# A change to a kernel

A Trainium2 kernel in raw Bass. Each change is traced through the code before it is run; then its result is given, and at the end why.

## The inputs

From the reference program:

~~~python
kernel_name = 'mk_gps_d1_gnn_r32_1caf4e'
~~~

The reference program's inputs, by name, type and shape:

~~~text
x: float32 [3125, 256]
src: int32 [50000]
dst: int32 [50000]
edge_attr_128: float32 [50000, 128]
L0_gnn_W_edge: float32 [128, 256]
L0_gnn_b_edge: float32 [256]
L0_gnn_W1: float32 [256, 256]
L0_gnn_b1: float32 [256]
L0_gnn_W2: float32 [256, 256]
L0_gnn_b2: float32 [256]
L0_gnn_eps: float32 []
L0_gnn_gamma: float32 [256]
L0_gnn_beta: float32 [256]
L0_mix_Wq: float32 [256, 256]
L0_mix_Wkv: float32 [512, 256]
L0_mix_Wproj: float32 [256, 256]
L0_mix_bproj: float32 [256]
L0_ffn_Wr: float32 [256, 8]
L0_ffn_br: float32 [8]
L0_ffn_ln_g: float32 [8, 256]
L0_ffn_ln_b: float32 [8, 256]
L0_ffn_W1: float32 [8, 256, 1024]
L0_ffn_b1: float32 [8, 1024]
L0_ffn_W2: float32 [8, 1024, 256]
L0_ffn_b2: float32 [8, 256]
~~~

## The kernel

This version passes the check below. Parts that the changes do not touch are left out, as marked.

~~~python
import concourse.bass as bass
from concourse import mybir
from contextlib import ExitStack
F32 = mybir.dt.float32
F32R = mybir.dt.float32r
I32 = mybir.dt.int32
ALU = mybir.AluOpType
ACT = mybir.ActivationFunctionType
AX = mybir.AxisListType
PE = mybir.EngineType.PE
DVE = mybir.EngineType.DVE
ACT_ENGINE = mybir.EngineType.Activation
POOL = mybir.EngineType.Pool
P = 128
NODES, DIM = 3125, 256
EDGES, EDGE_DIM = 50000, 128
EXPERTS, HIDDEN = 8, 1024
HEAD_DIM = 32
HALVES = DIM // P
TILE = 125
TILES = NODES // TILE
CHUNK_TILES = 5
CHUNKS = TILES // CHUNK_TILES
GT = 6
GROUP = GT * P
GROUPS = -(-EDGES // GROUP)
# ... lines 27 to 32 left out
WINDOW = P
# ... lines 34 to 36 left out
NODES_PAD = COLS * COL_CHUNKS
# ... lines 38 to 44 left out
W_PIECE = 512
RAWS = 3
# ... lines 47 to 53 stand in the diff
DMA_ROWS = 112
assert GROUPS % 2 == 0 and SLOTS <= LIST and YS == TOKS and MAIN % TOKS == 0 and MAIN % 2 == 0 and CHUNKS % 2 == 1 and 2 * (TILES + COL_CHUNKS) + 2 == GROUPS == SPLITS + 2
class Chain:
    def __init__(self, eng, sem, base=0):
        self.eng, self.sem, self.base, self.n = eng, sem, base, 0
# ... lines 59 to 62 left out
def build(nc, a, out):
    with ExitStack() as ctx:
        def sb(name, shape, dt=F32):
            return ctx.enter_context(nc.sbuf_tensor(name, shape, dt))
        def sem(name):
            return ctx.enter_context(nc.semaphore(name))
        node_table = nc.dram_tensor("node_table", [NODES, DIM], F32).ap()
# ... lines 70 to 75 left out
        qT = sb("qT", [P, HALVES, NODES_PAD])
        xs = sb("xs", [P, TILES, DIM])
        work_offset = next_offset()
        work = sb("work", [P, 9216])
        wts_offset = next_offset()
        wts = sb("wts", [P, 10752])
        def view(t, lo, *dims):
            n = 1
            for d in dims:
                n *= d
            v = t[:, lo:lo + n]
            if len(dims) == 2:
                v = v.rearrange("p (a b) -> p a b", b=dims[1])
            if len(dims) == 3:
                v = v.rearrange("p (a b c) -> p a b c", b=dims[1], c=dims[2])
            return v
        ea = view(work, 0, 2, GT, EDGE_DIM)
        xg_work = view(work, 1536, 2, GT, DIM)
# ... lines 94 to 101 stand in the diff
        xnT = view(work, 5120, 4 * CHUNK_TILES, TILE).rearrange("p (u t h) c -> p u t h c", u=2, h=HALVES)
        ob = view(work, 6400, 2, 2 * CHUNK_TILES, P)
        oa = view(work, 0, 2, 2 * CHUNK_TILES, P)
        rt = view(work, 0, 6, TILES, EXPERTS)
        oh = work[:, 5120:5120 + 4 * CHUNK_TILES * LIST].rearrange("p (u s t c) -> p u s t c", u=2, s=2, t=CHUNK_TILES)
        tok = view(work, 0, TOKS, DIM)
# ... lines 108 to 121 left out
        agg = view(wts, 5120, DIM)
        early = wts[:, 5376:]
        dst_i = early[0:GROUPS, 0:GROUP].bitcast(I32)
        dst_f = early[0:GROUPS, 768:768 + GROUP]
# ... lines 126 to 131 stand in the diff
        srcT = sb("srcT", [P, GROUPS, GT], I32)
        idx_cur = sb("idx_cur", [P, GT], I32)
        base_row = sb("base_row", [1, P], I32)
        miss_i = sb("miss_i", [1, 1], I32)
        gstat = sb("gstat", [GROUPS, 4])
        w_edge = sb("w_edge", [P, DIM])
        eaT = sb("eaT", [P, 2, GT, P])
        w1 = sb("w1", [P, HALVES, DIM])
        w2 = sb("w2", [P, HALVES, DIM])
        wqT = sb("wqT", [P, HALVES, DIM])
# ... lines 142 to 147 stand in the diff
        B1, B2, GAMMA, BETA, BPROJ = range(5)
        eps1 = sb("eps1", [P, 1])
        tiny = sb("tiny", [P, 1])
        ln_g = sb("ln_g", [P, EXPERTS, HALVES])
        ln_b = sb("ln_b", [P, EXPERTS, HALVES])
        iota_i = sb("iota_i", [P, P], I32)
        iota_f = sb("iota_f", [P, P])
        part_i = sb("part_i", [P, 1], I32)
        part_f = sb("part_f", [P, 1])
        ident = sb("ident", [P, P])
        below = sb("below", [P, P])
        ones = sb("ones", [P, P])
# ... lines 160 to 166 stand in the diff
        eq = sb("eq", [P, HALVES, TILE])
        rq = sb("rq", [P, HALVES, TILE])
# ... lines 169 to 181 left out
        tokid = sb("tokid", [P, TILES])
        tokid_i = sb("tokid_i", [P, TILES], I32)
# ... lines 184 to 188 left out
        first_i = sb("first_i", [1, EXPERTS], I32)
        more_i = sb("more_i", [1, 1], I32)
        tokc = sb("tokc", [P, TOKS], I32)
        rowc = sb("rowc", [P, 2], I32)
        banks = ctx.enter_context(nc.psum_tensor("banks", [P, 8 * 512], F32))
# ... lines 194 to 202 stand in the diff
        pool_passed = sem("pool_passed")
        consts_made = sem("consts_made")
# ... lines 205 to 207 left out
        var_ready = sem("var_ready")
        sd_ready = sem("sd_ready")
# ... lines 210 to 216 stand in the diff
        ids_T = sem("ids_T")
        ids_used = sem("ids_used")
        tables_ready = sem("tables_ready")
        wT_ready = sem("wT_ready")
        wT_copied = sem("wT_copied")
# ... lines 222 to 226 left out
        eaT_ps = sem("eaT_ps")
# ... lines 228 to 231 left out
        onehot_ready = sem("onehot_ready")
        agg_ready = sem("agg_ready")
# ... lines 234 to 240 stand in the diff
        mx_k = sem("mx_k")
        mx_q = sem("mx_q")
        mx_q_out = sem("mx_q_out")
# ... lines 244 to 327 left out
        def node_rows(dram, sbuf, c):
            d = dram[bass.ds(c * CHUNK_TILES * TILE, CHUNK_TILES * TILE), :].rearrange("(t p) d -> p t d", p=TILE)
            return [(d[0:DMA_ROWS], sbuf[0:DMA_ROWS]), (d[DMA_ROWS:TILE], sbuf[DMA_ROWS:TILE])]
# ... lines 331 to 344 left out
        def transpose_edges(pe, n, r, u, fresh=False):
            pe.wait_ge(ea_in[u], 16 * (r + 1))
            if not fresh:
                pe.wait_ge(eaT_ready, n)
            for j in range(GT):
                last = nc.tensor.transpose(bank[j // 3][:, (j % 3) * P:(j % 3 + 1) * P], ea[:, u, j], ident[:])
            return last
# ... lines 352 to 381 left out
        def copy_edges(act, n, u, fresh, alone=0):
# ... lines 383 to 385 left out
            nc.scalar.copy(eaT[:, u].rearrange("p (b k) c -> p b (k c)", b=2), eaT_out).then_inc(eaT_ready, 1)
# ... lines 387 to 395 left out
        def add_nodes(dve, n, r, b, u):
            for q in range(PAIRS):
                dve.wait_ge(e_ready, PAIRS * n + q + 1)
                dve.wait_ge(xg_in[b][q], 32 * (r + 1))
                nc.vector.tensor_tensor(msg[:, u, 2 * q:2 * q + 2],
                                        bank[2 + q][:].rearrange("p (k c) -> p k c", k=2),
                                        xg[b][:, 2 * q:2 * q + 2], ALU.add).then_inc(sums_done, 1)
        def add_window(dve, n, start, mixed, fresh=False):
# ... lines 404 to 406 left out
            dve.wait_ge(mx_h, mixed)
            w = hT[:, :, bass.ds(start, WINDOW)]
            nc.vector.tensor_tensor(w, bank[5][:, DIM:2 * DIM].rearrange("p (h c) -> p h c", h=HALVES),
                                    w, ALU.add).then_inc(agg_read, 1)
        def mixed_by(n):
            return min(TILES, n // 2 + 1)
# ... lines 413 to 428 left out
        def store_split(sp, i):
            e, lo = i // W_PIECES, i % W_PIECES * W_PIECE
            sp.wait_ge(raw_low, i + 1)
            sp.dma_start(split_table[e, :, lo:lo + W_PIECE], raw_hi[i % RAWS][:].bitcast(F32)).then_inc(split_stored[i % RAWS], 16)
            sp.dma_start(split_table[e, :, W_COLS + lo:W_COLS + lo + W_PIECE], raw_lo[i % RAWS][:].bitcast(F32)).then_inc(split_stored[i % RAWS], 16)
        def round_high(act, i):
# ... lines 435 to 437 left out
            nc.scalar.copy(raw_hi[i % RAWS][:], raw[i % RAWS]).then_inc(raw_high, 1)
# ... lines 439 to 446 left out
        def load_biases(sp, e):
            sp.dma_start(bias[:, e % 2, 0:HIDDEN], a["L0_ffn_b1"][e].partition_broadcast(P)).then_inc(bias_in[e % 2], 16)
            sp.dma_start(bias[:, e % 2, HIDDEN:HIDDEN + DIM], a["L0_ffn_b2"][e].partition_broadcast(P)).then_inc(bias_in[e % 2], 16)
        @block.sync
        def _(sp):
            def load_x(c):
                for d, s in node_rows(a["x"], xs[:, c * CHUNK_TILES:(c + 1) * CHUNK_TILES], c):
                    sp.dma_start(s, d).then_inc(x_in[c], 16)
            load_x(0)
            sp.wait_ge(ids_memset, 2)
            for name, t in (("dst", dst_i), ("src", src_i)):
                v = a[name]
                full = (GROUPS - 1) * GROUP
                sp.dma_start(t[0:GROUPS - 1], v[0:full].rearrange("(g e) -> g e", e=GROUP)).then_inc(ids_in, 16)
                sp.dma_start(t[GROUPS - 1:GROUPS, 0:TAIL], v[full:EDGES].unsqueeze(0)).then_inc(ids_in, 16)
            for c in range(1, CHUNKS):
# ... lines 463 to 490 stand in the diff
                    load_raw(sp, n - 3)
                c = n - 2 * TILES - 1
                if 0 <= c < CHUNKS:
                    for d, s in node_rows(a["x"], xs[:, c * CHUNK_TILES:(c + 1) * CHUNK_TILES], c):
                        sp.dma_start(s, d).then_inc(x_again, 16)
            load_tail(sp, GROUPS - 1, 1, 0)
            for i in range(GROUPS - 4, SPLITS):
# ... lines 498 to 504 stand in the diff
                    n0 = (w + 1) * GROUPS
                    with sp.Fori(0, GROUPS - 1) as g:
# ... lines 507 to 525 left out
            sp.wait_ge(y_sum, CHUNKS)
# ... lines 527 to 530 left out
            for e in range(EXPERTS):
                if e == 1:
                    sp.wait_ge(x1_stats, CHUNKS)
                    sp.wait_ge(tk_ready, CHUNKS)
                    sp.wait_ge(x1_stored, 32 * CHUNKS)
# ... lines 536 to 553 left out
        def _(pool):
            step = Chain(pool, pool_chain)
            nc.gpsimd.iota(iota_i[:], pattern=[[1, P]], base=0, channel_multiplier=0).then_inc(consts_made, 1)
            nc.gpsimd.iota(part_i[:], pattern=[[1, 1]], base=0, channel_multiplier=1).then_inc(consts_made, 1)
            nc.gpsimd.iota(tokid_i[:], pattern=[[TILE, TILES]], base=0, channel_multiplier=1).then_inc(consts_made, 1)
            step(nc.gpsimd.memset(ident[:], 0.0))
            nc.gpsimd.affine_select(out=ident[:], in_=ident[:], compare_op=ALU.not_equal, fill=1.0, base=0,
                                    pattern=[[-1, P]], channel_multiplier=1).then_inc(consts_made, 1)
            nc.gpsimd.memset(ones[:], 1.0).then_inc(consts_made, 1)
            step(nc.gpsimd.memset(below[:], 1.0))
            nc.gpsimd.affine_select(out=below[:], in_=below[:], compare_op=ALU.is_gt, fill=0.0, base=0,
                                    pattern=[[1, P]], channel_multiplier=-1).then_inc(consts_made, 1)
            step(nc.gpsimd.memset(blocks[:], 0.0))
# ... lines 567 to 587 stand in the diff
                if n >= NB:
                    pool.wait_ge(sums_done, PAIRS * (n - NB + 1))
                for j in range(GT):
# ... lines 591 to 596 stand in the diff
                    with pool.Fori(0, GROUPS) as g:
                        m = w * GROUPS + g
# ... lines 599 to 611 left out
            def add_attention(c, u):
                pool.wait_ge(y_relu, 2 * c + 2)
                nc.gpsimd.tensor_tensor(y_cur[:, u], y_cur[:, u], qT[:, :, bass.ds(c * (CHUNK_TILES * TILE), CHUNK_TILES * TILE)],
                                        ALU.add).then_inc(y_sum, 1)
            for c in range(CHUNKS):
                add_attention(c, c % 2)
            def weigh_slots(c, u, fresh):
                if not fresh:
                    pool.wait_ge(list_step, c - 1)
                ts_ = bass.ds(c * CHUNK_TILES, CHUNK_TILES)
# ... lines 622 to 630 left out
            for u in range(2):
                pool.wait_ge(tk_stored[u], 32 * ((CHUNKS + 1 - u) // 2))
            pool.wait_ge(x1_stored, 32 * CHUNKS)
# ... lines 634 to 644 left out
            def put(j, u, b, fresh=False):
# ... lines 646 to 651 left out
                pool.indirect_dma_start(out=out, out_offset=bass.IndirectOffsetOnAxis(ap=rowc[:, u:u + 1], axis=0),
                                        in_=ys[:, b], in_offset=None, bounds_check=NODES - 1, oob_is_err=False,
                                        compute_op=ALU.add).then_inc(acc_in, 16)
# ... lines 655 to 671 left out
                    put(MAIN + k, k % 2, k)
            with pool.Else():
# ... lines 674 to 726 stand in the diff
                for h in range(HALVES):
                    last = nc.tensor.matmul(bank[7][:, h * (P + 2):h * (P + 2) + P + 1], k_t[0:TILE, h * P:(h + 1) * P],
# ... lines 729 to 731 left out
            def context_transpose():
                pe.wait_ge(ctx_masked, 4)
                pe.wait_ge(mx_q_out, 2 * TILES)
# ... lines 735 to 754 left out
            def attn_out(c):
# ... lines 756 to 759 left out
                for o in range(HALVES):
                    for h in range(HALVES):
                        last = nc.tensor.matmul(bank[6 + o][:, 0:COLS], attn_w[:, h, o * P:(o + 1) * P], qn[:, h],
# ... lines 763 to 768 stand in the diff
                if n + 1 < GROUPS:
                    transpose_group(n + 1)
# ... lines 771 to 791 left out
            with pe.If(again > 0):
# ... lines 793 to 797 left out
                with pe.Fori(0, WINDOWS) as w:
                    with pe.Fori(0, GROUPS) as g:
                        n = (w + 1) * GROUPS + g
                        transpose_edges(pe, n, n - GROUPS + GROUPS // 2, 0).then_inc(eaT_ps, 1)
# ... lines 802 to 968 left out
        def _(act):
            loads = [
                (w_natural[:, 0:2], a["L0_mix_Wq"].rearrange("(r p) c -> p r c", p=P)),
                (w_natural[:, 2:6], a["L0_mix_Wkv"].rearrange("(r p) c -> p r c", p=P)),
                (w_natural[:, 6:8], a["L0_mix_Wproj"].rearrange("(r p) c -> p r c", p=P)),
# ... lines 974 to 1003 stand in the diff
                    act.wait_ge(mx_k, t)
                    act.wait_ge(mx_ctx, t)
                nc.scalar.activation(ek[0:TILE], bank[6][0:TILE, 0:DIM], ACT.Exp).then_inc(mx_kv_out, 1)
                nc.scalar.activation(rk[0:TILE], bank[6][0:TILE, 0:DIM], ACT.Relu).then_inc(mx_kv_out, 1)
                nc.scalar.copy(v_t[0:TILE, :, 0:P], bank[6][0:TILE, DIM:2 * DIM].rearrange("p (h c) -> p h c", h=HALVES)
                               ).then_inc(mx_kv_out, 1)
            def mix_q(t):
                act.wait_ge(mx_q, t + 1)
                if t >= 1:
                    act.wait_ge(mx_qT, t)
                nc.scalar.activation(eq[:], by_half(bank[6]), ACT.Exp).then_inc(mx_q_out, 1)
                nc.scalar.activation(rq[:], by_half(bank[6]), ACT.Relu).then_inc(mx_q_out, 1)
# ... lines 1016 to 1019 left out
            def copy_attn_w():
                act.wait_ge(aw_ps, 1)
                nc.scalar.copy(attn_w[:], bank[7][:].rearrange("p (h c) -> p h c", h=2)).then_inc(aw_ready, 1)
# ... lines 1023 to 1029 left out
            def attn_bias(c):
                for o in range(HALVES):
                    act.wait_ge(ao_ps, 2 * c + o + 1)
                    nc.scalar.activation(qT[:, o, c * COLS:(c + 1) * COLS], bank[6 + o][:, 0:COLS], ACT.Identity,
# ... lines 1034 to 1041 stand in the diff
                    copy_group(n + 1)
                if 1 <= n <= 2 * TILES:
                    if n % 2 == 1:
                        mix_kv(n // 2)
# ... lines 1046 to 1051 stand in the diff
                if n > DEN0 and (n - DEN0 - 1) % 2 == 0 and (n - DEN0 - 1) // 2 < COL_CHUNKS:
                    attn_den((n - DEN0 - 1) // 2)
# ... lines 1054 to 1096 left out
            nc.scalar.activation(bns[:, 1], bns[:, 0], ACT.Sqrt).then_inc(bn_sd, 1)
# ... lines 1098 to 1104 left out
            def normalise(c, r, u, fresh):
                ts_ = bass.ds(c * CHUNK_TILES, CHUNK_TILES)
                act.wait_ge(l2_var, c + 1)
                nc.scalar.activation(ln[0:TILE, 6:8, ts_], ln[0:TILE, 2:4, ts_], ACT.Sqrt).then_inc(l2_sd, 1)
# ... lines 1109 to 1138 left out
            act.wait_ge(tk_ready, CHUNKS)
# ... lines 1140 to 1152 left out
            def slot_high(j, u, fresh):
# ... lines 1154 to 1156 left out
                nc.scalar.copy(xeT_hi[:, u], xeT[:, u]).then_inc(xe_hi, 1)
# ... lines 1158 to 1189 left out
        def _(dve):
            step = Chain(dve, dve_chain)
            def moments_to_ln(chain, t, n):
                s = st[0:TILE, bass.ds(t, n)].rearrange("p t s -> p s t")
                L = ln[0:TILE, :, bass.ds(t, n)]
                chain(nc.vector.tensor_tensor(L[:, 0], s[:, 1], s[:, 4], ALU.subtract))
                chain(nc.vector.tensor_tensor(L[:, 1], s[:, 1], s[:, 4], ALU.add))
                chain(nc.vector.tensor_tensor(L[:, 0], L[:, 0], L[:, 0], ALU.mult))
                chain(nc.vector.tensor_tensor(L[:, 2], s[:, 2], s[:, 5], ALU.add))
                chain(nc.vector.scalar_tensor_tensor(out=L[:, 2], in0=L[:, 2], scalar=4.0 / DIM, in1=L[:, 0],
                                                     op0=ALU.mult, op1=ALU.add))
# ... lines 1201 to 1264 stand in the diff
                if t >= 1:
                    dve.wait_ge(mx_ctx, t)
                nc.vector.scalar_tensor_tensor(out=k_t[0:TILE], in0=ek[0:TILE], scalar=1.0, in1=rk[0:TILE],
                                               op0=ALU.min, op1=ALU.add).then_inc(mx_k, 1)
            def mix_q(t):
                dve.wait_ge(mx_q_out, 2 * t + 2)
                nc.vector.scalar_tensor_tensor(out=qT[:, :, t * TILE:(t + 1) * TILE], in0=eq[:], scalar=1.0, in1=rq[:],
                                               op0=ALU.min, op1=ALU.add).then_inc(mx_qT, 1)
            def mask_context():
                dve.wait_ge(mx_ctx, TILES)
                for h in range(HALVES):
                    c = bank[7][:, h * (P + 2):h * (P + 2) + P + 1]
                    nc.vector.tensor_tensor(ctx_m[:, h], c[:, 0:P], blocks[:], ALU.mult).then_inc(ctx_masked, 1)
                    nc.vector.tensor_scalar(ksum_m[:, h], blocks[:], c[:, P:P + 1], None, ALU.mult
                                            ).then_inc(ctx_masked, 1)
            def attn_inverse(c, k):
# ... lines 1281 to 1283 left out
                nc.vector.reciprocal(d, d).then_inc(den_inv, 1)
            def attn_norm(c):
# ... lines 1286 to 1288 left out
                nc.vector.scalar_tensor_tensor(out=qn, in0=dinv[:, c % 2], scalar=1e6,
                                               in1=qT[:, :, c * COLS:(c + 1) * COLS],
                                               op0=ALU.min, op1=ALU.mult).then_inc(qn_ready, 1)
# ... lines 1292 to 1327 left out
            with dve.If(again > 0):
                nc.vector.tensor_scalar(rel, rel, float(WINDOW), None, ALU.is_ge).then_inc(pass_tables, 1)
                dve.wait_ge(pass_tables, 1)
                nc.vector.scalar_tensor_tensor(out=rel, in0=dst_f, scalar=float(4 * FAR), in1=rel,
                                               op0=ALU.add, op1=ALU.mult).then_inc(pass_tables, 1)
                dve.wait_ge(pass_tables, 2)
                nc.vector.tensor_scalar(rel, rel, float(4 * FAR), None, ALU.subtract).then_inc(pass_tables, 1)
# ... lines 1335 to 1338 left out
                with dve.Fori(0, WINDOWS) as w:
# ... lines 1340 to 1346 left out
                    nc.vector.tensor_scalar(relT[:], relT[:], float(WINDOW), None, ALU.subtract).then_inc(pass_done, 1)
# ... lines 1348 to 1363 left out
            nc.vector.tensor_scalar(bns[:, 0], mv[:, :, 1], LN_EPS, None, ALU.add).then_inc(bn_var, 1)
            dve.wait_ge(bn_sd, 1)
            step(nc.vector.reciprocal(bns[:, 1], bns[:, 1]))
            step(nc.vector.tensor_tensor(bns[:, 2], bns[:, 1], cvec[:, GAMMA], ALU.mult))
            step(nc.vector.tensor_tensor(bns[:, 0], bns[:, 2], mv[:, :, 0], ALU.mult))
            nc.vector.tensor_tensor(bns[:, 3], cvec[:, BETA], bns[:, 0], ALU.subtract).then_inc(bn_ready, 1)
            dve.wait_ge(x_again, 32 * CHUNKS)
            def residual(c):
                dve.wait_ge(y_T, c + 1)
                for b, m in enumerate((2, 2, 1)):
                    rows = xs[0:TILE, bass.ds(c * CHUNK_TILES + 2 * b, m)]
                    nc.vector.tensor_tensor(rows, bank[b][0:TILE, 0:m * DIM].rearrange("p (m d) -> p m d", m=m), rows,
                                            ALU.add).then_inc(x1_ready, 1)
# ... lines 1377 to 1383 left out
            def norm_of_rows(c):
                chain = Chain(dve, l2_chain, c * L2_STEPS)
                ts_ = bass.ds(c * CHUNK_TILES, CHUNK_TILES)
# ... lines 1387 to 1391 left out
                nc.vector.tensor_scalar(L[3], L[3], LN_EPS, None, ALU.add).then_inc(l2_var, 1)
# ... lines 1393 to 1395 left out
                nc.vector.scalar_tensor_tensor(out=L[5], in0=L[1], scalar=-0.5, in1=L[4],
                                               op0=ALU.mult, op1=ALU.mult).then_inc(l2_ready, 1)
                assert chain.n == L2_STEPS
            def scale_logits(c):
                dve.wait_ge(tk_lg, c + 1)
                back = ln[0:TILE, 7, bass.ds(c * CHUNK_TILES, CHUNK_TILES)].unsqueeze(2).to_broadcast([TILE, CHUNK_TILES, EXPERTS])
                nc.vector.tensor_tensor(logits[0:TILE, bass.ds(c * CHUNK_TILES, CHUNK_TILES)],
                                        bank[(7, 3)[c % 2]][0:TILE, 0:CHUNK_TILES * EXPERTS].rearrange("p (t e) -> p t e", e=EXPERTS),
                                        back, ALU.mult).then_inc(tk_scaled, 1)
# ... lines 1405 to 1416 left out
            dve.wait_ge(tk_scaled, CHUNKS)
# ... lines 1418 to 1431 left out
            nc.vector.tensor_tensor(R[:, 2], R[:, 0], R[:, 1], ALU.add).then_inc(cnt_ready, 1)
# ... lines 1433 to 1444 left out
            X = ex[0:TILE]
# ... lines 1446 to 1463 left out
            def mark_slots(c, u, fresh):
# ... lines 1465 to 1467 left out
                ts_ = bass.ds(c * CHUNK_TILES, CHUNK_TILES)
# ... lines 1469 to 1574 left out
~~~

## The check

Each version is built for the chip and then run in the instruction-level simulator with its race detector on. The run must end, and the outputs must be finite and agree with the reference within bounds. A version can fail by a data race, a semaphore race, a deadlock, NaN or inf, wrong values, a read of memory that it has not written, or a refusal by the build. The simulator fills memory that was never written with NaN and refuses most reads of bytes that still belong to an earlier tile. The race detector takes semaphore waits and drains, with what follows from them, as order. Queue order serves between TensorE's matmuls and transposes, except in the row-tile case below; on another engine it does not order a compute instruction's write after an earlier compute instruction's read, whatever the distance. It also counts as data races, when nothing orders them, two engines on one PSUM bank and 32-partition quadrant, reads included; two matmuls from different row tiles of one tiling mode into one bank and quadrant; and two Pool instructions in which different Q7 cores both read or both write the same 16 partitions, the cores being counted from each operand's start partition. A wait on an engine's compute instruction covers its earlier compute instructions. Most reads of SBUF or PSUM bytes last written under another tensor's name are refused, padding included.

## Change 1, to the kernel above

~~~diff
--- before.py
+++ after.py
@@ -47,7 +47,11 @@
 STORE_LAG = 6
 W_PIECES = W_COLS // W_PIECE
 SPLITS = EXPERTS * W_PIECES
-CONST_DMAS = 18
+CONST_DMAS = 10
+WEIGHT_DMAS = 8
+XW = 264
+STAGES = 4
+LEAD = ((0,), (1, 2), (3, 4))
 L2_STEPS = 10
 FAR = 8192
 LN_EPS = 1e-5
@@ -94,8 +98,8 @@
         xg = [xg_work[:, 0], xg_work[:, 1]]
         msg = view(work, 4608, 2, GT, DIM)
         onehot = view(work, 7680, 2, GT, P)
-        table_stage = view(work, 1536, 2, CHUNK_TILES, DIM)
-        w_natural = view(work, 6144, 8, DIM)
+        table_stage = view(work, 1536, STAGES * CHUNK_TILES, DIM).rearrange("p (u t) d -> p u t d", u=STAGES)
+        w_natural = view(work, 7168, 8, DIM)
         z1 = view(work, 0, 2, HALVES, COLS)
         y_cur = view(work, 0, 2, HALVES, CHUNK_TILES * TILE)
         xn_cur = view(work, 2560, 2, CHUNK_TILES, DIM)
@@ -126,6 +130,7 @@
         rel = early[0:GROUPS, 1536:1536 + GROUP]
         src_i = early[0:GROUPS, 2304:2304 + GROUP].bitcast(I32)
         src_f = early[0:GROUPS, 3072:3072 + GROUP]
+        span = early[0:GROUPS, 3840:3840 + GROUP]
         qn = view(early, 2304, HALVES, COLS)
         dinv = view(early, 3200, 2, HALVES, COLS)
         relT = sb("relT", [P, GROUPS, GT])
@@ -142,6 +147,7 @@
         wkvT = sb("wkvT", [P, HALVES, 2 * DIM])
         wpT = sb("wpT", [P, HALVES, DIM])
         wr = sb("wr", [P, HALVES, EXPERTS])
+        wc = sb("wc", [P, HALVES, EXPERTS])
         br = sb("br", [P, EXPERTS])
         b_edge = sb("b_edge", [P, DIM])
         cvec = sb("cvec", [P, 5, HALVES])
@@ -160,7 +166,6 @@
         blocks = sb("blocks", [P, P])
         st = sb("st", [P, TILES, 6])
         ln = sb("ln", [P, 8, TILES])
-        xT_t = sb("xT_t", [P, 2, HALVES, P])
         ek = sb("ek", [P, DIM])
         k_t = sb("k_t", [P, DIM])
         v_t = sb("v_t", [P, HALVES, P + 2])
@@ -194,9 +199,16 @@
         bank = [banks[:, i * 512:(i + 1) * 512] for i in range(8)]
         pair01 = banks[:, 0:2 * 512].rearrange("p (b c) -> p b c", b=2)
         eaT_out = pair01[:, :, 0:3 * P]
-        xT_out = pair01[:, :, 3 * P:3 * P + TILE]
         x_in = [sem(f"x_in{c}") for c in range(CHUNKS)]
         consts_in = sem("consts_in")
+        weights_in = sem("weights_in")
+        xT_ps = sem("xT_ps")
+        xT_copied = sem("xT_copied")
+        wc_ready = sem("wc_ready")
+        xw_done = sem("xw_done")
+        top_ready = sem("top_ready")
+        top_T = sem("top_T")
+        miss_known = sem("miss_known")
         b_edge_in = sem("b_edge_in")
         ids_in = sem("ids_in")
         pool_chain = sem("pool_chain")
@@ -210,7 +222,7 @@
         ln_ready = sem("ln_ready")
         xn_ready = sem("xn_ready")
         rows_ready = sem("rows_ready")
-        rows_stored = [sem(f"rows_stored{i}") for i in range(2)]
+        rows_stored = [sem(f"rows_stored{i}") for i in range(STAGES)]
         ids_memset = sem("ids_memset")
         rel_ready = sem("rel_ready")
         base_T = sem("base_T")
@@ -234,7 +246,6 @@
         agg_read = sem("agg_read")
         agg_copied = sem("agg_copied")
         agg_T = sem("agg_T")
-        mx_xT = sem("mx_xT")
         mx_h = sem("mx_h")
         mx_kv = sem("mx_kv")
         mx_kv_out = sem("mx_kv_out")
@@ -463,28 +474,24 @@
                 load_x(c)
             load_edges(sp, 0, 0, 0, True)
             load_edges(sp, 1, 1, 1, True)
-            loads = [
-                (eps1[:], a["L0_gnn_eps"].partition_broadcast(P)),
-                (wr[:], a["L0_ffn_Wr"].rearrange("(k p) e -> p k e", p=P)),
-                (br[:], a["L0_ffn_br"].partition_broadcast(P)),
-            ]
+            loads = [(br[:], a["L0_ffn_br"].partition_broadcast(P))]
             for n, name in enumerate(("L0_gnn_b1", "L0_gnn_b2", "L0_gnn_gamma", "L0_gnn_beta", "L0_mix_bproj")):
                 loads.append((cvec[:, n], a[name].rearrange("(h p) -> p h", p=P)))
             for t, name in ((ln_g, "L0_ffn_ln_g"), (ln_b, "L0_ffn_ln_b")):
                 for h in range(HALVES):
                     loads.append((t[:, :, h], a[name][:, h * P:(h + 1) * P].rearrange("e p -> p e")))
-            assert len(loads) + 6 == CONST_DMAS
-            with nc.allow_non_contiguous_dma(reason="small columns of constants"):
-                for s, d in loads:
-                    sp.dma_start(s, d).then_inc(consts_in, 16)
+            assert len(loads) == CONST_DMAS
             for c in range(CHUNKS):
                 sp.wait_ge(rows_ready, c + 1)
-                for d, s in node_rows(node_table, table_stage[:, c % 2], c):
-                    sp.dma_start(d, s).then_inc(rows_stored[c % 2], 16)
+                for d, s in node_rows(node_table, table_stage[:, c % STAGES], c):
+                    sp.dma_start(d, s).then_inc(rows_stored[c % STAGES], 16)
             for i in range(RAWS):
                 load_raw(sp, i)
             for n in range(2, GROUPS - 1):
                 load_edges(sp, n, n, n % 2, False)
+                with nc.allow_non_contiguous_dma(reason="small columns of constants"):
+                    for s, d in loads[2 * (n - 2):2 * (n - 1)]:
+                        sp.dma_start(s, d).then_inc(consts_in, 16)
                 if n >= STORE_LAG:
                     store_split(sp, n - STORE_LAG)
                 if n >= RAWS + 3:
@@ -498,7 +505,7 @@
                 load_raw(sp, i)
             for i in range(GROUPS - 1 - STORE_LAG, SPLITS):
                 store_split(sp, i)
-            sp.wait_ge(tables_ready, 3)
+            sp.wait_ge(miss_known, 1)
             again = sp.value_load(miss_i[0:1, 0:1], min_val=0, max_val=1)
             with sp.If(again > 0):
                 with sp.Fori(0, WINDOWS) as w:
@@ -567,21 +574,12 @@
             for b in range(P // HEAD_DIM):
                 s = slice(b * HEAD_DIM, (b + 1) * HEAD_DIM)
                 step(nc.gpsimd.memset(blocks[s, s], 1.0))
-            nc.gpsimd.memset(xT_t[:], 0.0).then_inc(consts_made, 1)
             nc.gpsimd.memset(tiny[:], 1e-30).then_inc(tiny_made, 1)
             nc.gpsimd.memset(qT[:, :, NODES:NODES_PAD], 0.0).then_inc(consts_made, 1)
             nc.gpsimd.memset(v_t[:], 1.0).then_inc(consts_made, 1)
             nc.gpsimd.memset(hT[:], 0.0).then_inc(h_zero, 1)
-            pool.wait_ge(b_edge_in, 16)
-            for c in range(CHUNKS - 1):
-                pool.wait_ge(xn_ready, CHUNK_TILES * (c + 1))
-                if c >= 2:
-                    pool.wait_ge(rows_stored[c % 2], 32 * (c // 2))
-                nc.gpsimd.tensor_tensor(table_stage[0:TILE, c % 2], xs[0:TILE, c * CHUNK_TILES:(c + 1) * CHUNK_TILES],
-                                        b_edge[0:TILE].unsqueeze(1).to_broadcast([TILE, CHUNK_TILES, DIM]), ALU.add
-                                        ).then_inc(rows_ready, 1)
-            for c in range(2):
-                pool.wait_ge(rows_stored[c], 32 * ((CHUNKS + 1 - c) // 2))
+            for u in range(STAGES):
+                pool.wait_ge(rows_stored[u], 32 * len(range(u, CHUNKS, STAGES)))
             pool.wait_ge(tables_ready, 3)
             for n in range(GROUPS):
                 rows = P if n < GROUPS - 1 else TAIL_ROWS
@@ -591,6 +589,7 @@
                     pool.indirect_dma_start(out=xg[n % NB][0:rows, j], out_offset=None, in_=node_table,
                                             in_offset=bass.IndirectOffsetOnAxis(ap=srcT[0:rows, n, j:j + 1], axis=0)
                                             ).then_inc(xg_in[n % NB][j // 2], 16)
+            pool.wait_ge(miss_known, 1)
             again = pool.value_load(miss_i[0:1, 0:1], min_val=0, max_val=1)
             with pool.If(again > 0):
                 with pool.Fori(0, WINDOWS) as w:
@@ -674,53 +673,71 @@
                 pool.nop()
         @block.tensor
         def _(pe):
-            pe.wait_ge(consts_made, 9)
+            pe.wait_ge(consts_made, 8)
+            def x_transpose(c):
+                pe.wait_ge(xn_ready, CHUNK_TILES * (c + 1))
+                pe.wait_ge(xT_copied, 3 * c)
+                for k in range(CHUNK_TILES):
+                    for h in range(HALVES):
+                        o = ((k % 2) * HALVES + h) * TILE
+                        last = nc.tensor.transpose(bank[k // 2][:, o:o + TILE],
+                                                   xs[0:TILE, c * CHUNK_TILES + k, h * P:(h + 1) * P], ident[0:TILE, 0:TILE])
+                last.then_inc(xT_ps, 1)
+            def x_route(c):
+                pe.wait_ge(wc_ready, 1)
+                pe.wait_ge(xT_copied, 3 * c + 3)
+                for t in range(c * CHUNK_TILES, (c + 1) * CHUNK_TILES):
+                    for h in range(HALVES):
+                        last = nc.tensor.matmul(bank[7][0:TILE, XW + t * EXPERTS:XW + (t + 1) * EXPERTS],
+                                                qT[:, h, t * TILE:(t + 1) * TILE], wc[:, h], start=(h == 0), stop=(h == 1))
+                last.then_inc(xw_done, 1)
             pe.wait_ge(rel_ready, 1)
-            nc.tensor.transpose(bank[6][0:1, 0:GROUPS], gstat[:, 0:1], ident[0:GROUPS, 0:GROUPS])
-            nc.tensor.transpose(bank[6][0:1, P:P + GROUPS], gstat[:, 1:2], ident[0:GROUPS, 0:GROUPS]).then_inc(base_T, 1)
+            nc.tensor.transpose(bank[6][0:1, 0:GROUPS], gstat[:, 0:1], ident[0:GROUPS, 0:GROUPS]).then_inc(base_T, 1)
             for j in range(GT):
                 nc.tensor.transpose(bank[4][:, j * GROUPS:(j + 1) * GROUPS], rel[:, j:GROUP:GT], ident[0:GROUPS, 0:GROUPS])
             for j in range(GT):
                 last = nc.tensor.transpose(bank[5][:, j * GROUPS:(j + 1) * GROUPS], src_f[:, j:GROUP:GT], ident[0:GROUPS, 0:GROUPS])
             last.then_inc(ids_T, 1)
-            pe.wait_ge(consts_in, CONST_DMAS * 16)
+            x_transpose(0)
+            pe.wait_ge(weights_in, WEIGHT_DMAS * 16)
+            pe.wait_ge(tables_ready, 3)
+            for k in range(HALVES):
+                nc.tensor.matmul(bank[7][:, 0:EXPERTS], ones[:], wr[:, k], start=(k == 0), stop=(k == 1))
             for rb in range(8):
                 for k in range(HALVES):
                     if rb < 2:
-                        o = bank[0][:, k * 256 + rb * P:k * 256 + (rb + 1) * P]
+                        o = bank[3][:, k * 256 + rb * P:k * 256 + (rb + 1) * P]
                     elif rb < 6:
-                        o = bank[1 + k][:, (rb - 2) * P:(rb - 1) * P]
+                        o = bank[4 + k][:, (rb - 2) * P:(rb - 1) * P]
                     else:
-                        o = bank[3][:, k * 256 + (rb - 6) * P:k * 256 + (rb - 5) * P]
+                        o = bank[6][:, k * 256 + (rb - 6) * P:k * 256 + (rb - 5) * P]
                     last = nc.tensor.transpose(o, w_natural[:, rb, k * P:(k + 1) * P], ident[:])
             last.then_inc(wT_ready, 1)
+            x_transpose(1)
+            x_transpose(2)
+            x_route(0)
+            x_transpose(3)
+            x_route(1)
+            x_transpose(4)
+            x_route(2)
             pe.wait_ge(wT_copied, 4)
-            pe.wait_ge(tables_ready, 3)
-            def mix_transpose(t):
-                pe.wait_ge(xn_ready, t + 1)
+            pe.wait_ge(top_ready, 1)
+            nc.tensor.transpose(bank[6][0:1, 0:GROUPS], gstat[:, 1:2], ident[0:GROUPS, 0:GROUPS]).then_inc(top_T, 1)
+            def transpose_group(n):
+                transpose_edges(pe, n, n // 2, n % 2, n == 0).then_inc(eaT_ps, 1)
+            def mix_kv(t):
+                pe.wait_ge(mx_q_out, 2 * t)
+                if t == 0:
+                    pe.wait_ge(miss_known, 1)
                 for k in range(HALVES):
-                    last = nc.tensor.transpose(bank[k][:, 3 * P:3 * P + TILE], xs[0:TILE, t, k * P:(k + 1) * P],
-                                               ident[0:TILE, 0:TILE])
-                return last
-            def transpose_group(n):
-                if n > 0:
-                    pe.wait_ge(mx_h, mixed_by(n - 1))
-                last = transpose_edges(pe, n, n // 2, n % 2, n == 0)
-                if n % 2 == 0 and n < 2 * TILES:
-                    last = mix_transpose(n // 2)
-                last.then_inc(eaT_ps, 1)
-            def mix_kv(t):
-                pe.wait_ge(mx_xT, t + 1)
-                pe.wait_ge(mx_q_out, 2 * t)
-                for k in range(HALVES):
-                    last = nc.tensor.matmul(bank[6][0:TILE, :], xT_t[:, t % 2, k, 0:TILE], wkvT[:, k], start=(k == 0), stop=(k == 1))
+                    last = nc.tensor.matmul(bank[6][0:TILE, :], qT[:, k, t * TILE:(t + 1) * TILE], wkvT[:, k], start=(k == 0), stop=(k == 1))
                 last.then_inc(mx_kv, 1)
             def mix_q(t):
                 pe.wait_ge(mx_kv_out, 3 * t + 3)
                 for o in range(HALVES):
                     for k in range(HALVES):
-                        last = nc.tensor.matmul(bank[6][:, o * P:(o + 1) * P], wqT[:, k, o * P:(o + 1) * P],
-                                                xT_t[:, t % 2, k], start=(k == 0), stop=(k == 1))
+                        last = nc.tensor.matmul(bank[6][:, o * P:o * P + TILE], wqT[:, k, o * P:(o + 1) * P],
+                                                qT[:, k, t * TILE:(t + 1) * TILE], start=(k == 0), stop=(k == 1))
                 last.then_inc(mx_q, 1)
             def mix_context(t):
                 pe.wait_ge(mx_k, t + 1)
@@ -763,6 +780,8 @@
                                                 start=(h == 0), stop=(h == 1))
                     last.then_inc(ao_ps, 1)
             transpose_group(0)
+            x_route(3)
+            x_route(4)
             for n in range(GROUPS):
                 if n >= 2:
                     turn_window(pe, n - 2)
@@ -974,30 +993,44 @@
                 (w_edge[:], a["L0_gnn_W_edge"]),
                 (w1[:], a["L0_gnn_W1"].rearrange("(k p) c -> p k c", p=P)),
                 (w2[:], a["L0_gnn_W2"].rearrange("(k p) c -> p k c", p=P)),
+                (eps1[:], a["L0_gnn_eps"].partition_broadcast(P)),
+                (wr[:], a["L0_ffn_Wr"].rearrange("(k p) e -> p k e", p=P)),
             ]
+            assert len(loads) == WEIGHT_DMAS
             act.dma_start(b_edge[:], a["L0_gnn_b_edge"].partition_broadcast(P)).then_inc(b_edge_in, 16)
-            for s, d in loads:
-                act.dma_start(s, d).then_inc(consts_in, 16)
+            with nc.allow_non_contiguous_dma(reason="small columns of constants"):
+                for s, d in loads:
+                    act.dma_start(s, d).then_inc(weights_in, 16)
             act.wait_ge(tiny_made, 1)
-            for c in range(CHUNKS):
-                ts_ = slice(c * CHUNK_TILES, (c + 1) * CHUNK_TILES)
-                act.wait_ge(var_ready, c + 1)
-                nc.scalar.activation(ln[0:TILE, 3, ts_], ln[0:TILE, 2, ts_], ACT.Sqrt).then_inc(sd_ready, 1)
-                act.wait_ge(ln_ready, c + 1)
-                for t in range(c * CHUNK_TILES, (c + 1) * CHUNK_TILES):
+            def normalise_x(r, chunks):
+                lo, hi = chunks[0] * CHUNK_TILES, (chunks[-1] + 1) * CHUNK_TILES
+                act.wait_ge(var_ready, r + 1)
+                nc.scalar.activation(ln[0:TILE, 3, lo:hi], ln[0:TILE, 2, lo:hi], ACT.Sqrt).then_inc(sd_ready, 1)
+                act.wait_ge(ln_ready, r + 1)
+                for t in range(lo, hi):
                     nc.scalar.activation(xs[0:TILE, t], xs[0:TILE, t], ACT.Identity, bias=ln[0:TILE, 5, t:t + 1],
                                          scale=ln[0:TILE, 4, t:t + 1]).then_inc(xn_ready, 1)
+            def copy_xT(c):
+                act.wait_ge(xT_ps, c + 1)
+                for b, m in enumerate((2, 2, 1)):
+                    t = c * CHUNK_TILES + 2 * b
+                    nc.scalar.copy(qT[:, :, t * TILE:(t + m) * TILE].rearrange("p h (m c) -> p h m c", m=m),
+                                   bank[b][:, 0:m * HALVES * TILE].rearrange("p (m h c) -> p h m c", m=m, h=HALVES)
+                                   ).then_inc(xT_copied, 1)
+            normalise_x(0, LEAD[0])
+            copy_xT(0)
+            normalise_x(1, LEAD[1])
+            copy_xT(1)
             act.wait_ge(wT_ready, 1)
-            nc.scalar.copy(wqT[:], bank[0][:].rearrange("p (k c) -> p k c", k=2)).then_inc(wT_copied, 1)
+            nc.scalar.copy(wqT[:], bank[3][:].rearrange("p (k c) -> p k c", k=2)).then_inc(wT_copied, 1)
             for k in range(2):
-                nc.scalar.copy(wkvT[:, k], bank[1 + k][:]).then_inc(wT_copied, 1)
-            nc.scalar.copy(wpT[:], bank[3][:].rearrange("p (k c) -> p k c", k=2)).then_inc(wT_copied, 1)
+                nc.scalar.copy(wkvT[:, k], bank[4 + k][:]).then_inc(wT_copied, 1)
+            nc.scalar.copy(wpT[:], bank[6][:].rearrange("p (k c) -> p k c", k=2)).then_inc(wT_copied, 1)
+            normalise_x(2, LEAD[2])
+            for c in range(2, CHUNKS):
+                copy_xT(c)
             act.wait_ge(xn_ready, TILES)
             nc.scalar.preload_act_table(ACT.Exp)
-            def mix_xT(t):
-                if t >= 2:
-                    act.wait_ge(mx_q, t - 1)
-                nc.scalar.copy(xT_t[:, t % 2, :, 0:TILE], xT_out).then_inc(mx_xT, 1)
             def mix_kv(t):
                 act.wait_ge(mx_kv, t + 1)
                 if t >= 1:
@@ -1034,8 +1067,6 @@
                                          bias=cvec[:, BPROJ, o:o + 1]).then_inc(ao_ready, 1)
             def copy_group(n):
                 copy_edges(act, n, n % 2, n < 2)
-                if n % 2 == 0 and n < 2 * TILES:
-                    mix_xT(n // 2)
             copy_group(0)
             for n in range(GROUPS):
                 if n + 1 < GROUPS:
@@ -1046,6 +1077,7 @@
                     else:
                         mix_q(n // 2 - 1)
                 if n == 2 * TILES:
+                    act.wait_ge(consts_in, CONST_DMAS * 16)
                     copy_context()
                 if n == DEN0:
                     copy_attn_w()
@@ -1201,64 +1233,72 @@
                 chain(nc.vector.tensor_scalar(L[:, 2], L[:, 2], 0.25, LN_EPS, ALU.mult, ALU.add))
             nc.vector.memset(dst_i, FAR).then_inc(ids_memset, 1)
             nc.vector.memset(src_i, 0).then_inc(ids_memset, 1)
-            def norm_of_x(c):
-                dve.wait_ge(x_in[c], 32)
-                ts_ = slice(c * CHUNK_TILES, (c + 1) * CHUNK_TILES)
-                for t in range(c * CHUNK_TILES, (c + 1) * CHUNK_TILES):
-                    last = nc.vector.bn_stats(st[0:TILE, t], xs[0:TILE, t])
+            def norm_of_x(r, chunks):
+                lo, n = chunks[0] * CHUNK_TILES, len(chunks) * CHUNK_TILES
+                for c in chunks:
+                    dve.wait_ge(x_in[c], 32)
+                    for t in range(c * CHUNK_TILES, (c + 1) * CHUNK_TILES):
+                        last = nc.vector.bn_stats(st[0:TILE, t], xs[0:TILE, t])
                 step(last)
-                moments_to_ln(step, c * CHUNK_TILES, CHUNK_TILES)
+                moments_to_ln(step, lo, n)
                 dve.sem_inc(var_ready, 1)
-                dve.wait_ge(sd_ready, c + 1)
-                step(nc.vector.reciprocal(ln[0:TILE, 4, ts_], ln[0:TILE, 3, ts_]))
-                nc.vector.scalar_tensor_tensor(out=ln[0:TILE, 5, ts_], in0=ln[0:TILE, 1, ts_], scalar=-0.5,
-                                               in1=ln[0:TILE, 4, ts_], op0=ALU.mult, op1=ALU.mult).then_inc(ln_ready, 1)
-            norm_of_x(0)
+                dve.wait_ge(sd_ready, r + 1)
+                step(nc.vector.reciprocal(ln[0:TILE, 4, lo:lo + n], ln[0:TILE, 3, lo:lo + n]))
+                nc.vector.scalar_tensor_tensor(out=ln[0:TILE, 5, lo:lo + n], in0=ln[0:TILE, 1, lo:lo + n], scalar=-0.5,
+                                               in1=ln[0:TILE, 4, lo:lo + n], op0=ALU.mult, op1=ALU.mult).then_inc(ln_ready, 1)
+            def add_bias(c):
+                dve.wait_ge(xn_ready, CHUNK_TILES * (c + 1))
+                if c >= STAGES:
+                    dve.wait_ge(rows_stored[c % STAGES], 32)
+                nc.vector.tensor_tensor(table_stage[0:TILE, c % STAGES], xs[0:TILE, c * CHUNK_TILES:(c + 1) * CHUNK_TILES],
+                                        b_edge[0:TILE].unsqueeze(1).to_broadcast([TILE, CHUNK_TILES, DIM]), ALU.add
+                                        ).then_inc(rows_ready, 1)
+            norm_of_x(0, LEAD[0])
             dve.wait_ge(ids_in, 64)
             step(nc.vector.tensor_copy(dst_f, dst_i))
             step(nc.vector.tensor_reduce(gstat[:, 0:1], dst_f, AX.X, ALU.min))
             step(nc.vector.tensor_scalar(gstat[:, 0:1], gstat[:, 0:1], 0.0, float(NODES - 1), ALU.max, ALU.min))
             step(nc.vector.tensor_scalar(rel, dst_f, gstat[:, 0:1], None, ALU.subtract))
-            step(nc.vector.scalar_tensor_tensor(out=src_f, in0=dst_f, scalar=float(FAR), in1=rel,
-                                                op0=ALU.is_lt, op1=ALU.mult))
-            step(nc.vector.tensor_reduce(gstat[:, 1:2], src_f, AX.X, ALU.max))
             step(nc.vector.tensor_copy(src_f, src_i))
             nc.vector.memset(gstat[:, 2:3], 0.0).then_inc(rel_ready, 1)
-            norm_of_x(1)
-            dve.wait_ge(consts_made, 9)
+            norm_of_x(1, LEAD[1])
+            dve.wait_ge(b_edge_in, 16)
+            add_bias(0)
+            dve.wait_ge(consts_made, 8)
             step(nc.vector.tensor_copy(iota_f[:], iota_i[:]))
-            step(nc.vector.tensor_copy(part_f[:], part_i[:]))
-            step(nc.vector.tensor_copy(tokid[:], tokid_i[:]))
             dve.wait_ge(ids_T, 1)
             nc.vector.tensor_copy(srcT[:], bank[5][:, 0:GT * GROUPS].rearrange("p (j g) -> p g j", j=GT)
                                   ).then_inc(tables_ready, 1)
-            step(nc.vector.tensor_copy(relT[:], bank[4][:, 0:GT * GROUPS].rearrange("p (j g) -> p g j", j=GT)))
-            step(nc.vector.tensor_copy(base_row[:, 0:GROUPS], bank[6][0:1, 0:GROUPS]))
-            step(nc.vector.tensor_reduce(gstat[0:1, 3:4], bank[6][0:1, P:P + GROUPS], AX.X, ALU.max))
-            nc.vector.tensor_scalar(miss_i[:], gstat[0:1, 3:4], float(WINDOW), None, ALU.is_ge).then_inc(tables_ready, 1)
-            nc.vector.memset(gstat[:, 2:3], 0.0).then_inc(tables_ready, 1)
-            dve.wait_ge(tables_ready, 3)
-            for c in range(2, CHUNKS):
-                norm_of_x(c)
-            dve.wait_ge(b_edge_in, 16)
-            dve.wait_ge(xn_ready, TILES)
-            dve.wait_ge(rows_stored[0], 64)
-            dve.wait_ge(rows_ready, CHUNKS - 1)
-            nc.vector.tensor_tensor(table_stage[0:TILE, 0], xs[0:TILE, TILES - CHUNK_TILES:TILES],
-                                    b_edge[0:TILE].unsqueeze(1).to_broadcast([TILE, CHUNK_TILES, DIM]), ALU.add
-                                    ).then_inc(rows_ready, 1)
-            dve.wait_ge(consts_in, CONST_DMAS * 16)
+            nc.vector.tensor_copy(relT[:], bank[4][:, 0:GT * GROUPS].rearrange("p (j g) -> p g j", j=GT)
+                                  ).then_inc(tables_ready, 1)
+            nc.vector.tensor_copy(base_row[:, 0:GROUPS], bank[6][0:1, 0:GROUPS]).then_inc(tables_ready, 1)
+            norm_of_x(2, LEAD[2])
+            for c in range(1, CHUNKS - 1):
+                add_bias(c)
+            dve.wait_ge(wT_ready, 1)
+            nc.vector.scalar_tensor_tensor(out=wc[:], in0=bank[7][:, 0:EXPERTS].unsqueeze(1).to_broadcast([P, HALVES, EXPERTS]),
+                                           scalar=-1.0 / DIM, in1=wr[:], op0=ALU.mult, op1=ALU.add).then_inc(wc_ready, 1)
+            add_bias(CHUNKS - 1)
             step(nc.vector.tensor_scalar(eps1[:], eps1[:], 1.0, None, ALU.add))
-            dve.wait_ge(wT_ready, 1)
+            step(nc.vector.tensor_copy(part_f[:], part_i[:]))
+            step(nc.vector.tensor_copy(tokid[:], tokid_i[:]))
+            step(nc.vector.scalar_tensor_tensor(out=span, in0=dst_f, scalar=float(FAR), in1=rel,
+                                                op0=ALU.is_lt, op1=ALU.mult))
+            nc.vector.tensor_reduce(gstat[:, 1:2], span, AX.X, ALU.max).then_inc(top_ready, 1)
+            dve.wait_ge(top_T, 1)
+            step(nc.vector.tensor_reduce(gstat[0:1, 3:4], bank[6][0:1, 0:GROUPS], AX.X, ALU.max))
+            nc.vector.tensor_scalar(miss_i[:], gstat[0:1, 3:4], float(WINDOW), None, ALU.is_ge).then_inc(miss_known, 1)
+            dve.wait_ge(miss_known, 1)
             def mix_h(t):
                 if t >= 2:
                     dve.wait_ge(agg_read, 2 * t - 3)
                 w = hT[:, :, t * TILE:(t + 1) * TILE]
-                nc.vector.scalar_tensor_tensor(out=w, in0=xT_out, scalar=eps1[:], in1=w, op0=ALU.mult, op1=ALU.add
-                                               ).then_inc(mx_h, 1)
+                nc.vector.scalar_tensor_tensor(out=w, in0=qT[:, :, t * TILE:(t + 1) * TILE], scalar=eps1[:], in1=w,
+                                               op0=ALU.mult, op1=ALU.add).then_inc(mx_h, 1)
             def h_group(n):
                 if n % 2 == 0 and n < 2 * TILES:
-                    dve.wait_ge(mx_xT, n // 2 + 1)
+                    if n // 2 % CHUNK_TILES == 0:
+                        dve.wait_ge(xT_copied, 3 * (n // 2 // CHUNK_TILES + 1))
                     mix_h(n // 2)
             def mix_k(t):
                 dve.wait_ge(mx_kv_out, 3 * t + 3)
~~~

### Trace

1. The diff in order.
   - Constants: CONST_DMAS 10, WEIGHT_DMAS 8, XW 264, STAGES 4, LEAD in three rounds.
   - Views in `work`: `table_stage` has four slots, `w_natural` starts at 7168. `span` is added in `early`.
   - `wc` is new and `xT_t` and `xT_out` go. Semaphores weights_in, xT_ps, xT_copied, wc_ready, xw_done, top_ready, top_T and miss_known arrive, `mx_xT` goes, and rows_stored has four members.
   - SP: constants load between edge loads, stores use slot c % 4, and `again` waits on miss_known.
   - Pool: bias adds and the `xT_t` memset go, and it waits on four rows_stored semaphores.
   - PE: x_transpose (banks 0-2), x_route (bank 7), weight transposes in banks 3-6, top_T in bank 6. mix_kv and mix_q read qT, and transpose_group loses `mx_h`.
   - ACT: normalise_x rounds, copy_xT into qT, weight copies from banks 3-6, consts_in wait at n = 50.
   - DVE: norm rounds, add_bias, wc, span, miss_i, and mix_h from qT.

2. Spaces. `table_stage` covers 1536 to 1536 + 20·256 = 6656, and `w_natural` covers 7168 to 9216, the end of `work`. They are disjoint. `span` covers 3840 to 4608 of the 5376 columns of `early`. SBUF shrinks: 512 floats go and 16 come.
   - GROUPS = 66, so the assert gives COL_CHUNKS = 7. `dinv` overlaps `span` only later, and DVE writes `span` through a `step` before waiting on miss_known.

3. Counts. Incs on consts_made: three iotas, ident, ones, below, the qT pad and v_t, which is 8; both printed waits say 8. ACT loads: six old plus eps1 and wr, which is 8. SP loads: 1 + 5 + 4 = 10, issued two per n for n = 2..6. `tables_ready` gets srcT, relT and base_row, which is 3.

4. Slots. Does chunk 4 overwrite slot 0 while chunk 0 is being stored? `dve.wait_ge(rows_stored[c % STAGES], 32)` needs both DMAs of chunk 0, and chunk 4's stores come only after rows_ready 5. Pool waits for 64, 32, 32, 32. The gathers into 1536..4608 and msg (which waits for xg_in) therefore follow every store. onehot at 7680 overlaps `w_natural`; DVE has waited for wT_ready. No fault here.

5. Could the start deadlock?
   - ACT normalise_x(0) gives xn_ready 5, and DVE passes sd_ready 1 and gives rel_ready. PE does x_transpose(0), xT_ps 1. ACT copies, xT_copied 3, then runs normalise_x(1), xn_ready 15.
   - DVE norm_of_x(1) and add_bias(0) finish, and ids_T was already given, so tables_ready reaches 3. PE does the weights and x_transpose(1), ACT copies to 6, and PE does x_transpose(2).
   - x_route(0) needs wc_ready. DVE reaches it after norm_of_x(2), which needs ACT past wT_ready and copy_xT(1); both hold. x_transpose(3) and (4) need xT_copied 9 and 12, supplied by copy_xT(2) and (3). top_ready needs only xn_ready 25 and stores. There is no cycle.

6. Banks 3-6. Weight transposes into 4, 5, 6 follow tables_ready 3, so DVE's reads are done. The top transpose into bank 6 follows `pe.wait_ge(wT_copied, 4)`. mix_kv(0) writes bank 6 after miss_known, which follows DVE's read. These are ordered.

7. Bank 7. The ones·wr sum covers columns 0..7, and DVE reads it after wT_ready. The first x_route waits for wc_ready, so no PE write meets that read. x_route uses 264..463, context uses at most 0..258. x_route precedes context in PE order. The Trainium skill says that a first matmul clears has_written over the whole 2 KiB bank. Each x_route pair completes before the next starts, so no open sum is lost.

8. Banks 0-2. x_transpose(c) opens with `pe.wait_ge(xT_copied, 3 * c)`, so c = 1 waits 3, c = 3 waits 9 and c = 4 waits 12. That covers copies of chunks 0..3. Which wait covers the copy of chunk 4, counts 13..15, before banks 0 and 1 are written again?
   - After x_transpose(4), PE runs x_route(2), waiting xT_copied 9, then `wT_copied` 4, then `top_ready` 1, then the bank 6 transpose.
   - Next comes `transpose_group(0)`, which calls `transpose_edges(pe, n, n // 2, n % 2, n == 0)` with fresh true. That path waits only on `ea_in[0]`, 16, and skips eaT_ready. It writes `bank[j // 3]`, banks 0 and 1, columns 0..383.
   - ACT's copy_xT(4) reads `bank[b][:, 0:m * HALVES * TILE]`, columns 0..499 of banks 0 and 1, after xT_ps 5.

9. Could order arrive through another engine? wT_copied is incremented on ACT before normalise_x(2), earlier than copy_xT(4). DVE's path to top_ready waits on xn_ready 25, wT_ready and rows_stored[0]; all ACT increments there precede the copy of chunk 4. DVE first waits on xT_copied in h_group, after miss_known. ea_in[0] comes from an early SP load. x_route(3) waits 12 and x_route(4) waits 15, but both follow transpose_group(0). The question stays open: PE writes banks 0 and 1 with nothing ordering it after ACT's read of the same columns. The Trainium skill describes a TensorE write against a ScalarE read in one bank and quadrant as a collision with wrong data.

10. Remaining places. qT tile t is overwritten by DVE mix_q(t) after mx_q_out 2t + 2, behind PE's qT reads, x_route(3) and (4) included. The order of DVE's mix_h(t) read against that write depends on the DVE loop, which is left out. miss_i is written before miss_known, and SP and Pool wait on it.

11. Weighing. Counts, slots, the start sequence and banks 3-7 hold. Banks 0 and 1 at the handover from x_transpose(4) to transpose_group(0) have no ordering edge on any schedule, and that falls before the main loop. If the write lands first, chunk 4 of qT would also hold edge data, but the detector should report the unordered pair first. The forecast is a data race on PSUM banks 0 and 1.

Verdict before the run: it fails with a data race (chance of passing: 5 in 100).

### Result

The version failed with a data race.

~~~text
PsumBankConflict: PSUM bank conflict (core 0): PE WRITE(banks) and the earlier Activation READ(banks) both use PSUM bank 0, partitions 0-31, and nothing orders them: the earlier instruction is Activation instruction #54 and engine PE is only synchronized with Activation instructions through #53.
Prior Instruction I-8528 : ACT TensorCopy wait:S[xT_ps]>=5 out=[dt.float32@qT_set+2500:[[6272, 128], [3136, 2], [1, 250]]] in=[dt.float32@banks_set:[[4096, 128], [125, 2], [250, 2], [1, 125]]]  update:S[xT_copied]++1
Current Instruction I-2669 :  PE Matmult wait:S[ea_in0]>=16 out=[dt.float32@banks_set:[[4096, 128], [1, 128]]] in=[dt.float32@ident_set:[[128, 128], [1, 128]], dt.float32@work_set:[[9216, 128], [1, 128]]] start_tensor_calc=True stop_tensor_calc=True is_transpose=True tile_size=(128, 128) tile_position=(0, 0) 
~~~

## Trying a fix

Step 9 found this fault. Activation #54 is `copy_xT(4)`'s bank 0 read: it waits for `xT_ps` 5, and output offset 2500 is 20 tiles of 125. The PE transpose waits only for `ea_in0` 16, in `transpose_group(0)`; a wait for `xT_copied` 15 must precede it.

~~~diff
--- before.py
+++ after.py
@@ -780,4 +780,5 @@
                                                 start=(h == 0), stop=(h == 1))
                     last.then_inc(ao_ps, 1)
+            pe.wait_ge(xT_copied, 3 * CHUNKS)
             transpose_group(0)
             x_route(3)
~~~

Count 15 is the last of the five chunks' three copies, so the reads of banks 0, 1 and 2 all precede the first edge transpose. ACT reaches those copies with xT_ps 5 already given, needing nothing later from PE, so no deadlock arises. What remains is a hidden fault in the main loop, above all mix_h's read of qT against mix_q's write, whose order on DVE rests on left-out lines. Chance of passing: 77 in 100.

The patched version passed the check.

The run confirms that waiting for `xT_copied` 15 before `transpose_group(0)` closes the fault, and no second one showed; the patched version was not run on a chip. The patch cures the fault. It gives up the overlap of the first edge transposes with ACT's copies of chunk 4, the bank 2 copy included, though those transposes write only banks 0 and 1. The forecast on `mix_h` and `mix_q` guessed at left-out lines.

## Why change 1 failed

The deciding rule comes from the check: two engines may not use one PSUM bank and quadrant without an order between them. Before the change, banks 0 and 1 held weight transposes, and `pe.wait_ge(wT_copied, 4)` stood before the first group. The Trainium skill's PSUM page says that such an overlap on trn2 raises `PSUM_COLLISION` and can corrupt the reads. The fault could show on a chip too; this version was not run on one.

The trace in hindsight. The verdict before the run was right, and by the right cause. Steps 8 and 9 decided it: the one found the unawaited copies of chunk 4, the other excluded the indirect routes, and the run confirms both.

Step 4's claim on `onehot` leans partly on left-out lines, and step 5's account of the start follows from printed ones; the patched version leaves both as they were, so its pass supports them in the simulator. Step 10 left the order of `mix_h(t)` against `mix_q(t)` open; the patched version changes neither, so its pass answers that in the simulator.

The trace never examined the DVE wait on `consts_in` that the change removed, although DVE still reads `cvec[:, GAMMA]` and `cvec[:, BETA]`. The patched version passes without it. Printed lines supply that order: ACT waits for `consts_in` in its main loop at n = 50, before the `ACT.Sqrt` that increments `bn_sd`, and DVE stands at `dve.wait_ge(bn_sd, 1)` before both reads.

To carry over. When a prologue starts using PSUM banks that the main loop's first, `fresh` pass writes without a wait, check that the write is ordered, by a direct wait or through another engine, after the last prologue read of those banks, and not only after an earlier one. A wait for the full count placed after that write does not protect it.
